# A change to a kernel

A Trainium2 kernel in raw Bass. Each change is traced through the code before it is run; then its result is given, and at the end why.

## The inputs

From the reference program:

~~~python
kernel_name = 'mk_xattn_ffn_d2_seqx_r8_fd53e4'
~~~

The reference program's inputs, by name, type and shape:

~~~text
x: float32 [4, 256, 256]
ctx_1024: float32 [4, 256, 128]
fside_BxSx2_0: float32 [4, 256, 2]
L0_xattn_in_proj_w: float32 [256, 128]
L0_xattn_conv_w: float32 [256, 1, 4]
L0_xattn_conv_b: float32 [256]
L0_xattn_x_proj_w: float32 [40, 256]
L0_xattn_dt_proj_w: float32 [256, 8]
L0_xattn_dt_proj_b: float32 [256]
L0_xattn_A_log: float32 [256, 16]
L0_xattn_D: float32 [256]
L0_ffn_w_gate: float32 [8, 256]
L0_ffn_w1: float32 [8, 704, 256]
L0_ffn_w2: float32 [8, 256, 704]
L0_ffn_w3: float32 [8, 704, 256]
L1_xattn_Wq: float32 [256, 256]
L1_xattn_Wkv: float32 [128, 512]
L1_xattn_Wout: float32 [256, 256]
L1_xattn_bout: float32 [256]
L1_ffn_ln_w: float32 [256]
L1_ffn_ln_b: float32 [256]
L1_ffn_W1: float32 [1024, 256]
L1_ffn_b1: float32 [1024]
L1_ffn_W2: float32 [256, 1024]
L1_ffn_b2: float32 [256]
~~~

## The kernel

This version passes the check below. Parts that the changes do not touch are left out, as marked.

~~~python
from contextlib import ExitStack
from functools import partial
import numpy as np
import concourse.bass as bass
from concourse import mybir
P = 128
B, L, H = 4, 256, 256
T = B * L
NT = T // P
CTX = 128
DI, NST, DTR, TAPS = 256, 16, 8, 4
ND = DI // P
PADL = L + TAPS - 1
E, I = 8, 704
IC = I // 2
KI = (I + P - 1) // P
SLOT_TILES = (2 * T + E * (P - 1)) // P
NHEAD, HD = 32, 8
HPU = 4
UNITS = B * NHEAD // HPU
HS = 32
F = 4 * H
BLK = 32
LUTN = 129
EPS = 1e-5
MAGIC = 12582912.0
F32, BF16, F16 = mybir.dt.float32, mybir.dt.bfloat16, mybir.dt.float16
I32, U32 = mybir.dt.int32, mybir.dt.uint32
ALU = mybir.AluOpType
ACT = mybir.ActivationFunctionType
AX = mybir.AxisListType
LOG1P = (2.00000002, 0.6666624, 0.40026449, 0.27953006, 0.28165458)
def _columns(*sizes):
    at, out = 0, {}
    for name, n in sizes:
        out[name] = (at, at + n)
        at += n
    return out, at
MIX, MIX_N = _columns(("in_proj", DI), ("x_proj_bc", ND * 96), ("x_proj_dt", ND * DTR), ("conv_w", ND * TAPS),
                      ("conv_b", ND), ("dt_b", ND), ("skip", ND), ("a_log", ND * NST))
CON, CON_N = _columns(("ident", P), ("lut", LUTN), ("lut_key", LUTN), ("expert_order", NT * E),
                      ("tile_index", SLOT_TILES + 1), ("ones", E), ("freq", NT * 8), ("rope_sign", NT * 8))
LATE, LATE_N = _columns(("wq", 2 * H), ("wkv", 2 * H), ("wout", 2 * H), ("bout", H), ("ln_w", H), ("ln_b", H),
                        ("b1", F), ("b2", H))
ROUTE, ROUTE_N = _columns(("w_gate", 2 * E), ("pos", NT * 8))
def need(eng, sem, value):
    if not isinstance(value, int) or value > 0:
        eng.wait_ge(sem, value)
def skewed(eng, count, stages):
    late = max(s for s, _ in stages)
    first = late + late % 2 + 2
    loops = (count - first) // 2
    def peeled(r):
        for s, stage in stages:
            if 0 <= r - s < count:
                stage(r - s, (r - s) % 2)
    for r in range(first):
        peeled(r)
    with eng.Fori(0, loops) as v:
        for j in range(2):
            for s, stage in stages:
                stage(v * 2 + (first + j - s), (j - s) % 2)
    for r in range(first + 2 * loops, count + late):
        peeled(r)
def build(nc, x, ctx_t, mix, dt_proj, route, w13, w2, late, ffn_w1, ffn_w2, con, con16, bc_select, ident_b, out,
          upto=4):
    routed = nc.dram_tensor("routed_rows", (SLOT_TILES * P, H), F32, kind="Internal").ap()
    expert_out = nc.dram_tensor("expert_rows", (SLOT_TILES * P, H), F32, kind="Internal").ap()
    with ExitStack() as ctx:
        def sb(name, shape, dt=F32):
            return ctx.enter_context(nc.sbuf_tensor(name, shape, dt))
        def sem(name):
            return ctx.enter_context(nc.semaphore(name))
        ps = ctx.enter_context(nc.psum_tensor("ps", [P, 8, 512], F32))
# ... lines 75 to 96 left out
        work = sb("work", [P, 8000])
        w13s = weights[:, 0:E * W13E].rearrange("p (e m k n) -> p e m k n", e=E, m=2, k=2)
        w2s = weights[:, E * W13E:].rearrange("p (e j n) -> p e j n", e=E, j=KI)
        class Carve:
            def __init__(self, base, at=0):
                self.base, self.at = base, at
            def __call__(self, n, dt=F32):
                words = n if dt in (F32, I32, U32) else (n + 1) // 2
                got = self.base[:, self.at:self.at + words]
                self.at += words
                assert self.at <= self.base.shape[1], (self.at, self.base.shape)
                return got if dt == F32 else got.bitcast(dt)
        def col(table, tensor, name, a=0, b=None):
            lo, hi = table[name]
            return tensor[:, lo + a:(hi if b is None else lo + b)]
        ident = col(CON, cons, "ident")
        ident16, before16, ones16 = (cons16[:, i * P:(i + 1) * P] for i in range(3))
        EARLY = 5
# ... lines 115 to 130 left out
        conv = c2(ND * T).rearrange("p (d t) -> p d t", d=ND)
        c3 = Carve(weights, EARLY * W13E + 16 * P + T // 2 + 3 * ND * T)
        sp_abs, sp_exp, sp_rec = (c3(ND * T) for _ in range(3))
        sp_relu = c3(ND * T)
        c3b = Carve(work, 3 * T)
        rem = c3b(T)
        sp_s, sp_s2 = sp_rec, sp_abs
        in_x, in_mix, in_misc, in_con, in_late, in_ffnw, out_done, zeroed = map(
            sem, ("in_x", "in_mix", "in_misc", "in_con", "in_late", "in_ffnw", "out_done", "zeroed"))
        in_w = sem("in_w")
        ln_stats, ln_mv, ln_sd, ln_out, ln_chain = map(sem, ("ln_stats", "ln_mv", "ln_sd", "ln_out", "ln_chain"))
        dve_step, act_step = sem("dve_step"), sem("act_step")
        zero_pad, proj_mm, proj_copied, conv_done, u_done = map(
            sem, ("zero_pad", "proj_mm", "proj_copied", "conv_done", "u_done"))
        xproj_mm, bc_top, dtl_copied, dt_mm, sp_parts, sp_sq, bc_split, dt_ready, a_ready = map(
            sem, ("xproj_mm", "bc_top", "dtl_copied", "dt_mm", "sp_parts", "sp_sq", "bc_split", "dt_ready", "a_ready"))
        b_mm, c_mm, c_copied, decay_done, drive_done, scan_done, prod_done, y_mm = map(
            sem, ("b_mm", "c_mm", "c_copied", "decay_done", "drive_done", "scan_done", "prod_done", "y_mm"))
        gate_done, gated, yt_mm, mixed = map(sem, ("gate_done", "gated", "yt_mm", "mixed"))
        xnt_mm, xnt_copied, logit_mm, picked, rank_mm, slots_ready, scattered = map(
            sem, ("xnt_mm", "xnt_copied", "logit_mm", "picked", "rank_mm", "slots_ready", "scattered"))
        wt_mm, wt_copied, wquant = map(sem, ("wt_mm", "wt_copied", "wquant"))
        row_in = [sem(f"row_in{i}") for i in range(2)]
        row_out = [sem(f"row_out{i}") for i in range(2)]
        row_mm, rowt_copied, up_mm, silu_done, h_done, ht_mm, ht_copied, down_mm, down_copied = map(
            sem, ("row_mm", "rowt_copied", "up_mm", "silu_done", "h_done", "ht_mm", "ht_copied", "down_mm",
                  "down_copied"))
        gathered = [sem(f"gathered{i}") for i in range(4)]
        combined = sem("combined")
        stack_zero, kv_mm, v_copied, roped, cast_hi, stacked, q_mm, rope_tab, sin_done = map(
            sem, ("stack_zero", "kv_mm", "v_copied", "roped", "cast_hi", "stacked", "q_mm", "rope_tab", "sin_done"))
        masked = sem("masked")
        t1_mm, t1_copied, mx_mm, mx_done, shift_done, t2_mm, t2_copied, s_mm, exp_done, v_unit = map(
            sem, ("t1_mm", "t1_copied", "mx_mm", "mx_done", "shift_done", "t2_mm", "t2_copied", "s_mm", "exp_done",
                  "v_unit"))
        pv_mm, o_copied, ot_mm, o_norm, at_mm, at_copied, wo_mm, attn_done = map(
            sem, ("pv_mm", "o_copied", "ot_mm", "o_norm", "at_mm", "at_copied", "wo_mm", "attn_done"))
        o_rec, shift_hi, fq_chain, f2_chain, hq_ready = map(
            sem, ("o_rec", "shift_hi", "fq_chain", "f2_chain", "hq_ready"))
        hq_mm, hq_copied, f1_mm, f1_done, gelu_done, fq_done, ft_mm, ft_copied, f2_mm, f2_done = map(
            sem, ("hq_mm", "hq_copied", "f1_mm", "f1_done", "gelu_done", "fq_done", "ft_mm", "ft_copied", "f2_mm",
                  "f2_done"))
        c = Carve(work)
        rt = [c(NT * E) for _ in range(12)]
        rt_lut = c(NT * LUTN)
        mask16 = c(NT * E, F16)
        small = [c(NT) for _ in range(6)]
        cum = c(4 * E)
        texp = c((SLOT_TILES + 1) * E)
        xnt_at = c.at
        xnt = c(2 * T).rearrange("p (k t) -> p k t", k=2)
        fwq = c(2 * T, BF16)
        fw_y = c(2 * T)
        fw_scr = [c(64) for _ in range(4)]
        c = Carve(work, xnt_at)
        xg = [c(H) for _ in range(2)]
        xgt = [c(2 * P) for _ in range(2)]
        silu_h = [c(I) for _ in range(2)]
        hbuf = [c(I) for _ in range(2)]
        c = Carve(work)
        ht = [c(KI * P).rearrange("p (j s) -> p j s", j=KI) for _ in range(2)]
        yrow = [c(H) for _ in range(2)]
        assert c.at <= xnt_at
# ... lines 194 to 197 left out
        late_end = c.at
        qst = c(UNITS * 2 * P, F16).rearrange("p (u t r) -> p u t r", u=UNITS, t=2)
        kst = c(UNITS * 2 * P, F16).rearrange("p (u t r) -> p u t r", u=UNITS, t=2)
        vst = c(UNITS * 2 * P).rearrange("p (u t r) -> p u t r", u=UNITS, t=2)
        rope_a = c(NT * H)
        rope_b = c(NT * H)
# ... lines 204 to 206 left out
        c = Carve(work)
        qkt = [c(4 * P, F16) for _ in range(2)]
        q2t = [c(2 * P, F16) for _ in range(2)]
        kmask = [c(HPU * L, F16).rearrange("p (j k) -> p j k", j=HPU) for _ in range(2)]
        pexp = [c(HPU * 2 * L) for _ in range(2)]
        vu = [c(2 * P).rearrange("p (t r) -> p t r", t=2) for _ in range(2)]
        ost = [c(L) for _ in range(2)]
        mx = [c(2 * HPU) for _ in range(2)]
        nml = c(2 * HPU)
        orec = c(2 * HPU)
        attn = rope_b.rearrange("p (t u r) -> p t u r", t=2, u=UNITS)
        attnt = xnt3
        c = Carve(weights, late_end)
# ... lines 220 to 236 left out
        QN = 2
        @block.sync
        def _(sp):
            sp.dma_start(ctxt[:], ctx_t).then_inc(in_mix, 16)
            sp.dma_start(mixp[:], mix).then_inc(in_mix, 16)
            sp.dma_start(dtp[0:DTR, :], dt_proj).then_inc(in_mix, 16)
            sp.dma_start(xa[:], x.rearrange("(t p) h -> p t h", p=P)).then_inc(in_x, 16)
            sp.dma_start(sel, bc_select).then_inc(in_misc, 16)
            sp.dma_start(cons[:], con).then_inc(in_con, 16)
            sp.dma_start(cons16[:], con16).then_inc(in_con, 16)
            sp.dma_start(identb[:], ident_b).then_inc(in_con, 16)
            sp.dma_start(routep[:], route).then_inc(in_con, 16)
            if upto >= 2:
                for e in range(EARLY):
                    sp.dma_start(w13s[:, e].rearrange("p m k n -> p (m k n)"), w13[e]).then_inc(in_w, 16)
                sp.wait_ge(zero_pad, 3)
                sp.dma_start(routed.rearrange("(i p) h -> p i h", p=P),
                             zrow[:].unsqueeze(1).broadcast_to([P, SLOT_TILES, H])).then_inc(zeroed, 16)
                sp.wait_ge(mixed, B)
                for m, src in enumerate((ffn_w1, ffn_w2)):
                    sp.dma_start(fw_raw[m], src).then_inc(in_ffnw, 16)
                for e in range(E):
                    sp.dma_start(w2s[:, e].rearrange("p j n -> p (j n)"), w2[e]).then_inc(in_w, 16)
                for e in range(EARLY + 2, E):
                    sp.dma_start(w13s[:, e].rearrange("p m k n -> p (m k n)"), w13[e]).then_inc(in_w, 16)
                sp.wait_ge(wquant, QN)
                for e in range(EARLY, EARLY + 2):
                    sp.dma_start(w13s[:, e].rearrange("p m k n -> p (m k n)"), w13[e]).then_inc(in_w, 16)
                sp.wait_ge(scattered, 32 * NT)
                def load_rows(i, b):
                    need(sp, row_mm, i - 1)
                    sp.dma_start(xg[b], routed[bass.ds(i * P, P), :]).then_inc(row_in[b], 16)
                def store_rows(i, b):
                    sp.wait_ge(down_copied, i + 1)
                    sp.dma_start(expert_out[bass.ds(i * P, P), :], yrow[b]).then_inc(row_out[b], 16)
                skewed(sp, SLOT_TILES, [(0, load_rows), (3, store_rows)])
            if upto >= 3:
                sp.wait_ge(down_mm, SLOT_TILES)
                sp.dma_start(late_s, late).then_inc(in_late, 16)
            if upto < 4:
                sp.wait_ge([None, mixed, combined, attn_done][upto], [None, B, NT, NT][upto])
                sp.dma_start(out.rearrange("(t p) h -> p t h", p=P), xa[:]).then_inc(out_done, 16)
                sp.wait_ge(out_done, 16)
            else:
                with sp.Fori(0, NT) as t:
                    sp.wait_ge(f2_done, t + 1)
                    sp.dma_start(out[bass.ds(t * P, P), :], xa[:, bass.ds(t, 1), :].rearrange("p a h -> p (a h)")) \
                      .then_inc(out_done, 16)
                sp.wait_ge(out_done, 16 * NT)
        @block.gpsimd
        def _(pool):
            nc.gpsimd.memset(xpad[:, :, :, 0:TAPS - 1], 0.0).then_inc(zero_pad, 1)
            nc.gpsimd.memset(bcst, 0.0).then_inc(zero_pad, 1)
            nc.gpsimd.memset(zrow[:], 0.0).then_inc(zero_pad, 1)
            def times_c(n, b):
                pool.wait_ge(c_copied, n + 1)
                for d in range(ND):
                    pool.wait_ge(scan_done, n * ND + (d + 1))
                    nc.gpsimd.tensor_tensor(state[b][d], state[b][d], crow[b], ALU.mult).then_inc(prod_done, 1)
            skewed(pool, NST, [(0, times_c)])
            if upto < 2:
                return
            pool.wait_ge(zeroed, 16)
            pool.wait_ge(slots_ready, 1)
            pool.wait_ge(ln_out, 2 * NT)
            for t in range(NT):
                for s in range(2):
                    pool.indirect_dma_start(
                        routed, bass.IndirectOffsetOnAxis(ap=slots_i[:, s, t:t + 1].bitcast(U32), axis=0),
                        xn[:, t, :], None).then_inc(scattered, 16)
            for b in range(2):
                pool.wait_ge(row_out[b], 16 * ((SLOT_TILES + 1 - b) // 2))
            pool.wait_ge(down_mm, SLOT_TILES)
            for t in range(NT):
                need(pool, combined, t - 3)
                for s in range(2):
                    pool.indirect_dma_start(
                        gat[t % 4][s], None, expert_out,
                        bass.IndirectOffsetOnAxis(ap=slots_i[:, s, t:t + 1].bitcast(U32), axis=0),
                        ).then_inc(gathered[t % 4], 16)
            if upto < 3:
                return
            nc.gpsimd.memset(kst.rearrange("p u t r -> p (u t r)").bitcast(U32), 0).then_inc(stack_zero, 1)
            nc.gpsimd.memset(vst.rearrange("p u t r -> p (u t r)").bitcast(U32), 0).then_inc(stack_zero, 1)
            nc.gpsimd.memset(qst.rearrange("p u t r -> p (u t r)").bitcast(U32), 0).then_inc(stack_zero, 1)
            pool.wait_ge(stack_zero, 3)
            nc.gpsimd.memset(kst.rearrange("p u t (j r) -> p (u t j) r", r=HS)[:, :, 24:26], 1.0) \
              .then_inc(stack_zero, 1)
            nc.gpsimd.memset(vst.rearrange("p u t (j r) -> p (u t j) r", r=HS)[:, :, 8:9], 1.0) \
              .then_inc(stack_zero, 1)
            for b in range(2):
                nc.gpsimd.memset(kmask[b].rearrange("p j k -> p (j k)").bitcast(U32), 0).then_inc(stack_zero, 1)
            pool.wait_ge(v_copied, NT)
            pool.wait_ge(stack_zero, 7)
            def copy_v(n, b):
                pool.wait_ge(masked, HPU * min(n + 3, UNITS) if isinstance(n, int) else n * HPU + 3 * HPU)
                need(pool, pv_mm, n - 1)
                nc.gpsimd.tensor_copy(vu[b], vst[:, bass.ds(n, 1)].rearrange("p a t r -> p (a t) r")) \
                  .then_inc(v_unit, 1)
            def mask_k(n, b):
                need(pool, v_unit, n - 2)
                pool.wait_ge(t1_copied, n + 1)
                for j in range(HPU):
                    need(pool, masked, n * HPU + j)
                    need(pool, s_mm, HPU * (n - 2) + (j + 1) if not isinstance(n, int) or n >= 2 else 0)
                    r = slice(j * HS, (j + 1) * HS)
                    nc.gpsimd.tensor_copy(kmask[b][r, j, :].bitcast(U32), qkt[b][r, 2 * P:4 * P].bitcast(U32)) \
                      .then_inc(masked, 1)
            skewed(pool, UNITS, [(0, mask_k), (2, copy_v)])
        @block.tensor
        def _(pe):
            mm = nc.tensor.matmul
            pe.wait_ge(in_mix, 48)
            for d in range(ND):
                for h in range(2):
                    last = mm(ps[:, 2 * d + h, :], col(MIX, mixp, "in_proj", d * P, (d + 1) * P),
                              ctxt[:, h * 512:(h + 1) * 512], start=True, stop=True)
                last.then_inc(proj_mm, 1)
            for d in range(ND):
                pe.wait_ge(u_done, d + 1)
                for h in range(2):
                    uh = u[:, d, h * 512:(h + 1) * 512]
                    mm(ps[0:96, 4 + h, :], col(MIX, mixp, "x_proj_bc", d * 96, (d + 1) * 96), uh,
                       start=(d == 0), stop=(d == ND - 1))
                    last = mm(ps[0:DTR, 6 + h, :], col(MIX, mixp, "x_proj_dt", d * DTR, (d + 1) * DTR), uh,
                              start=(d == 0), stop=(d == ND - 1))
            last.then_inc(xproj_mm, 1)
            pe.wait_ge(dtl_copied, 1)
            for d in range(ND):
                for h in range(2):
                    last = mm(ps[:, 2 * d + h, :], dtp[0:DTR, d * P:(d + 1) * P], dtl[0:DTR, h * 512:(h + 1) * 512],
                              start=True, stop=True)
                last.then_inc(dt_mm, 1)
            pe.wait_ge(sp_parts, 2 * ND)
            pe.wait_ge(bc_split, 1)
            pe.wait_ge(in_misc, 16)
            pe.wait_ge(in_con, 64)
            def spread(n, b):
                need(pe, drive_done, 2 * n)
                lhs = sel[:, bass.ds(n * P, P)]
                for h in range(2):
                    last = mm(ps[:, h, :], lhs, bcst[:, h * 512:(h + 1) * 512], start=True, stop=True)
                last.then_inc(b_mm, 1)
                need(pe, c_copied, n)
                lhs = sel[:, bass.ds(n * P + NST * P, P)]
                for h in range(2):
                    last = mm(ps[:, 2 + h, :], lhs, bcst[:, h * 512:(h + 1) * 512], start=True, stop=True)
                last.then_inc(c_mm, 1)
            def add_y(n, b):
                for d in range(ND):
                    pe.wait_ge(prod_done, n * ND + (d + 1))
                    for h in range(2):
                        last = mm(ps[:, 4 + 2 * d + h, :], ident, state[b][d][:, h * 512:(h + 1) * 512],
                                  start=isinstance(n, int) and n == 0, stop=isinstance(n, int) and n == NST - 1)
                    last.then_inc(y_mm, 1)
            skewed(pe, NST, [(0, spread), (2, add_y)])
            pe.wait_ge(gated, ND)
            for b in range(B):
# ... lines 395 to 401 left out
            def transpose_normed(dst_banks, seen):
                pe.wait_ge(ln_out, seen)
                for k in range(2):
                    for half in range(2):
                        for t in range(4):
                            last = nc.tensor.transpose(ps[:, dst_banks + 2 * k + half, t * P:(t + 1) * P],
                                                       xn[:, half * 4 + t, k * P:(k + 1) * P], ident)
                    last.then_inc(xnt_mm, 1)
            pe.wait_ge(mixed, B)
# ... lines 411 to 428 left out
            for m in range(QN):
                pe.wait_ge(wquant, m + 1)
                need(pe, wt_copied, 2 * m)
                for q in range(2):
                    for t in range(8):
                        src = fwq[:, t * H + q * P:t * H + (q + 1) * P] if m == 0 else \
                            fwq[:, q * F + t * P:q * F + (t + 1) * P]
                        last = nc.tensor.transpose(bankb[4 + q][:, t * P:(t + 1) * P], src, identb[:])
# ... lines 437 to 440 left out
            def expert_of(i):
                return pe.value_load(tile_expert[0:1, bass.ds(i, 1)], min_val=0, max_val=E - 1)
            def turn_rows(i, b):
                pe.wait_ge(row_in[b], (i // 2) * 16 + 16 if isinstance(i, int) else (i - b) * 8 + 16)
                need(pe, rowt_copied, i)
                for k in range(2):
                    last = nc.tensor.transpose(ps[:, 6, k * P:(k + 1) * P], xg[b][:, k * P:(k + 1) * P], ident)
                last.then_inc(row_mm, 1)
            def up(i, b):
                e = expert_of(i)
                pe.wait_ge(rowt_copied, i + 1)
                need(pe, h_done, i)
                for m in range(2):
                    for h in range(2):
                        for k in range(2):
                            last = mm(ps[:, 2 * m + h, 0:IC], xgt[b][:, k * P:(k + 1) * P],
                                      w13s[:, bass.ds(e, 1), m, k, h * IC:(h + 1) * IC]
                                      .rearrange("p a n -> p (a n)"), start=(k == 0), stop=(k == 1))
                    last.then_inc(up_mm, 1)
            def turn_h(i, b):
                pe.wait_ge(h_done, i + 1)
                need(pe, ht_copied, 2 * i)
                for j in range(KI):
                    w = min(P, I - j * P)
                    last = nc.tensor.transpose(ps[0:w, 4 + j // 3, (j % 3) * P:(j % 3 + 1) * P],
                                               hbuf[b][:, j * P:j * P + w], ident)
                    if j % 3 == 2:
                        last.then_inc(ht_mm, 1)
            def down(i, b):
                e = expert_of(i)
                pe.wait_ge(ht_copied, 2 * i + 2)
                need(pe, down_copied, i)
                for j in range(KI):
                    w = min(P, I - j * P)
                    last = mm(ps[:, 7, 0:H], ht[b][0:w, j, :],
                              w2s[0:w, bass.ds(e, 1), j, :].rearrange("p a n -> p (a n)"),
                              start=(j == 0), stop=(j == KI - 1))
                last.then_inc(down_mm, 1)
            skewed(pe, SLOT_TILES, [(2, turn_h), (0, turn_rows), (1, up), (2, down)])
            if upto < 3:
                return
            pe.wait_ge(in_late, 16)
            pe.wait_ge(down_copied, SLOT_TILES)
            for t in range(NT):
                last = mm(ps[:, t, :], ctxt[:, t * P:(t + 1) * P], col(LATE, late_s, "wkv"), start=True, stop=True)
                last.then_inc(kv_mm, 1)
            pe.wait_ge(roped, 1)
            transpose_normed(0, 3 * NT)
            pe.wait_ge(xnt_copied, 4)
            for t in range(NT):
                for k in range(2):
                    last = mm(ps[:, 4 + t // 2, (t % 2) * H:(t % 2 + 1) * H], xnt3[:, k, t * P:(t + 1) * P],
                              col(LATE, late_s, "wq", k * H, (k + 1) * H), start=(k == 0), stop=(k == 1))
            last.then_inc(q_mm, 1)
            pe.wait_ge(stacked, 2)
            pe.wait_ge(roped, 2)
            def turn_qk(n, b):
                need(pe, t2_copied, n - 1)
                need(pe, t1_copied, n)
                for a, st in enumerate((qst, kst)):
                    for t in range(2):
                        last = mm(ps[:, 6, (2 * a + t) * P:(2 * a + t + 1) * P],
                                  st[:, bass.ds(n, 1), t, :].rearrange("p a r -> p (a r)"), ident16,
                                  start=(a + t == 0), stop=(a + t == 3), skip_group_check=True)
                last.then_inc(t1_mm, 1)
            def row_scores(n, b, half):
                pe.wait_ge(t1_copied, n + 1)
                pe.wait_ge(masked, HPU * n + 2 * half + 2)
                need(pe, mx_done, 2 * n + half - 1)
                for t in range(2):
                    last = mm(ps[:, 2 * half + t, :], qkt[b][:, t * P:(t + 1) * P],
                              kmask[b][:, 2 * half:2 * half + 2, :].rearrange("p j k -> p (j k)"),
                              start=True, stop=True)
                last.then_inc(mx_mm, 1)
            def turn_q(n, b):
                pe.wait_ge(shift_done, n + 1)
                pe.wait_ge(t1_copied, n + 2 if not isinstance(n, int) else min(n + 2, UNITS))
                need(pe, t2_copied, n)
                for t in range(2):
                    last = mm(ps[:, 6, t * P:(t + 1) * P], qst[:, bass.ds(n, 1), t, :].rearrange("p a r -> p (a r)"),
                              ident16, start=(t == 0), stop=(t == 1), skip_group_check=True)
                last.then_inc(t2_mm, 1)
            def key_scores(n, b, half):
                pe.wait_ge(t2_copied, n + 1)
                for j in range(2 * half, 2 * half + 2):
                    need(pe, exp_done, HPU * n + (j - 1))
                    for t in range(2):
                        last = mm(ps[:, 4 + j % 2, t * L:(t + 1) * L], kmask[b][:, j, t * P:(t + 1) * P],
                                  q2t[b], start=(t == 0), stop=(t == 1), skip_group_check=True)
                    last.then_inc(s_mm, 1)
            def weigh_v(n, b):
                pe.wait_ge(exp_done, HPU * n + HPU)
                pe.wait_ge(v_unit, n + 1)
                need(pe, o_norm, n)
                for t in range(2):
                    for j in range(HPU):
                        last = mm(ps[j * HS:(j + 1) * HS, 7, 0:L], vu[b][:, t, j * HS:(j + 1) * HS],
                                  pexp[b][:, (j * 2 + t) * L:(j * 2 + t + 1) * L], start=(t == 0), stop=(t == 1),
                                  skip_group_check=True)
                last.then_inc(pv_mm, 1)
            def turn_o(n, b):
                pe.wait_ge(o_copied, n + 1)
                for t in range(2):
                    last = nc.tensor.transpose(ps[:, 7, L + t * P:L + (t + 1) * P], ost[b][:, t * P:(t + 1) * P],
                                               ident)
                last.then_inc(ot_mm, 1)
            skewed(pe, UNITS, [(2, turn_q), (1, partial(row_scores, half=0)), (4, turn_o),
                               (2, partial(key_scores, half=0)), (0, turn_qk), (1, partial(row_scores, half=1)),
                               (2, partial(key_scores, half=1)), (3, weigh_v)])
            pe.wait_ge(o_norm, UNITS)
            pe.wait_ge(mx_done, 2 * UNITS)
            for k in range(2):
                for t in range(NT):
                    last = nc.tensor.transpose(
                        ps[:, 2 * k + t // 4, (t % 4) * P:(t % 4 + 1) * P],
                        attn[:, t % 2, (t // 2) * 8 + 4 * k:(t // 2) * 8 + 4 * k + 4, :]
                        .rearrange("p u r -> p (u r)"), ident)
                last.then_inc(at_mm, 1)
            pe.wait_ge(at_copied, 2)
            for t in range(NT):
                for k in range(2):
                    last = mm(ps[:, 4 + t // 2, (t % 2) * H:(t % 2 + 1) * H], attnt[:, k, t * P:(t + 1) * P],
                              col(LATE, late_s, "wout", k * H, (k + 1) * H), start=(k == 0), stop=(k == 1))
            last.then_inc(wo_mm, 1)
            if upto < 4:
                return
            pe.wait_ge(hq_ready, 1)
            for k in range(2):
                for t in range(NT):
                    last = nc.tensor.transpose(bankb[k][:, t * P:(t + 1) * P],
                                               hqb[:, t * H + k * P:t * H + (k + 1) * P], identb[:])
                last.then_inc(hq_mm, 1)
            pe.wait_ge(hq_copied, 2)
            def widen(t, b):
                need(pe, f1_done, t - 1)
                for h in range(2):
                    for k in range(2):
                        last = mm(ps[:, 2 * b + h, :], hqt[:, k, bass.ds(t * P, P)], w1q[:, k, h * 512:(h + 1) * 512],
                                  start=(k == 0), stop=(k == 1))
                last.then_inc(f1_mm, 1)
            def turn_f(t, b):
                pe.wait_ge(fq_done, t + 1)
                need(pe, ft_copied, t - 1)
                for j in range(F // P):
                    last = nc.tensor.transpose(bankb[4 + b][:, j * P:(j + 1) * P], gq[b][:, j * P:(j + 1) * P],
                                               identb[:])
                last.then_inc(ft_mm, 1)
            def narrow(t, b):
                pe.wait_ge(ft_copied, t + 1)
                need(pe, f2_done, t - 1)
                for j in range(F // P):
                    last = mm(ps[:, 6 + b, 0:H], gqt[b][:, j, :], w2q[:, j, :], start=(j == 0),
                              stop=(j == F // P - 1))
                last.then_inc(f2_mm, 1)
            skewed(pe, NT, [(0, widen), (1, turn_f), (2, narrow)])
        @block.scalar
        def _(act):
            A = nc.scalar.activation
            ln_round = [0]
            def deviation():
                ln_round[0] += 1
                act.wait_ge(ln_mv, NT * ln_round[0])
                A(sd[:], mv[:, :, 1], ACT.Sqrt, bias=eps_t).then_inc(ln_sd, 1)
# ... lines 604 to 634 left out
            def decays(n, b):
                for d in range(ND):
                    need(act, scan_done, ND * (n - 2) + (d + 1) if not isinstance(n, int) or n >= 2 else 0)
                    A(decay[b][d], dts[:, d, :], ACT.Exp, scale=acoef[:, bass.ds(n + d * NST, 1)]) \
                        .then_inc(decay_done, 1)
            def copy_c(n, b):
                act.wait_ge(c_mm, n + 1)
                need(act, prod_done, ND * (n - 1))
                A(crow[b], ps[:, 2:4, :], ACT.Copy).then_inc(c_copied, 1)
            skewed(act, NST, [(0, decays), (0, copy_c)])
            if upto < 2:
                return
            def copy_normed(dst, bank, seen):
                for k in range(2):
                    act.wait_ge(xnt_mm, seen + k + 1)
                    A(dst[:, k, :], ps[:, bank + 2 * k:bank + 2 * k + 2, :], ACT.Copy).then_inc(xnt_copied, 1)
            deviation()
            copy_normed(xnt, 4, 0)
            for m, dst in enumerate((w1q, w2q)):
                for q in range(2):
                    act.wait_ge(wt_mm, 2 * m + q + 1)
                    if m == 0:
                        A(w1q[:, q, :], bankb[4 + q], ACT.Copy).then_inc(wt_copied, 1)
                    else:
                        A(w2q[:, :, q * P:(q + 1) * P], bankb[4 + q].rearrange("p (t r) -> p t r", r=P),
                          ACT.Copy).then_inc(wt_copied, 1)
            act.wait_ge(slots_ready, 1)
            act.wait_ge(logit_mm, 1)
            def copy_rows(i, b):
                act.wait_ge(row_mm, i + 1)
                need(act, up_mm, 2 * i - 2)
                A(xgt[b], ps[:, 6, 0:2 * P], ACT.Copy).then_inc(rowt_copied, 1)
            def silus(i, b):
                act.wait_ge(up_mm, 2 * i + 1)
                need(act, h_done, i - 1)
                A(silu_h[b].rearrange("p (h n) -> p h n", h=2), ps[:, 0:2, 0:IC], ACT.Silu).then_inc(silu_done, 1)
            def copy_ht(i, b):
                act.wait_ge(ht_mm, 2 * i + 1)
                need(act, down_mm, i - 1)
                A(ht[b][:, 0:3, :], ps[:, 4, 0:3 * P], ACT.Copy).then_inc(ht_copied, 1)
                act.wait_ge(ht_mm, 2 * i + 2)
                A(ht[b][:, 3:5, :], ps[:, 5, 0:2 * P], ACT.Copy)
                A(ht[b][0:I - 5 * P, 5, :], ps[0:I - 5 * P, 5, 2 * P:3 * P], ACT.Copy).then_inc(ht_copied, 1)
            skewed(act, SLOT_TILES, [(2, copy_ht), (0, copy_rows), (1, silus)])
            if upto < 3:
                return
            act.wait_ge(stack_zero, 5)
            for t in range(NT):
                act.wait_ge(kv_mm, t + 1)
                A(vst.rearrange("p (b g) t (j r) -> p b g t j r", b=B, r=HS)[:, t // 2, :, t % 2, :, 0:HD],
                  ps[:, t, H:2 * H].rearrange("p (g j r) -> p g j r", g=8, r=HD), ACT.Copy).then_inc(v_copied, 1)
            act.wait_ge(rope_tab, 1)
            A(ang, ang2, ACT.Sin).then_inc(sin_done, 1)
            def cast_stack(st, k):
                act.wait_ge(roped, k + 1)
                for t in range(NT):
                    dst = st.rearrange("p (b g) t (j r) -> p b g t j r", b=B, r=HS)[:, t // 2, :, t % 2]
                    src = rope_a[:, t * H:(t + 1) * H].rearrange("p (g j r) -> p g j r", g=8, r=HD)
                    second = 8 if k == 0 else 16
                    A(dst[:, :, :, 0:8], src, ACT.Copy).then_inc(cast_hi, 1)
                    A(dst[:, :, :, second:second + 8], src, ACT.Copy).then_inc(cast_hi, 1)
            cast_stack(kst, 0)
            deviation()
            copy_normed(xnt3, 0, 2)
            cast_stack(qst, 1)
            def copy_q2(n, b):
                act.wait_ge(t2_mm, n + 1)
                need(act, s_mm, HPU * (n - 1))
                A(q2t[b], ps[:, 6, 0:2 * P], ACT.Copy).then_inc(t2_copied, 1)
            def exps(n, b, half):
                need(act, pv_mm, n - 1)
                for j in range(2 * half, 2 * half + 2):
                    act.wait_ge(s_mm, HPU * n + (j + 1))
                    A(pexp[b][:, 2 * j * L:2 * (j + 1) * L], ps[:, 4 + j % 2, :], ACT.Exp,
                      scale=float(1.0 / np.sqrt(HD))).then_inc(exp_done, 1)
            def copy_qk(n, b):
                act.wait_ge(t1_mm, n + 1)
                need(act, mx_mm, 2 * (n - 1))
                need(act, masked, HPU * (n - 1))
                A(qkt[b], ps[:, 6, :], ACT.Copy).then_inc(t1_copied, 1)
            def copy_o(n, b):
                act.wait_ge(pv_mm, n + 1)
                need(act, ot_mm, n - 1)
                A(ost[b], ps[:, 7, 0:L], ACT.Copy).then_inc(o_copied, 1)
            skewed(act, UNITS, [(2, copy_q2), (4, copy_o), (2, partial(exps, half=0)), (0, copy_qk),
                                (2, partial(exps, half=1))])
            for k in range(2):
                act.wait_ge(at_mm, k + 1)
                A(attnt[:, k, :], ps[:, 2 * k:2 * k + 2, :], ACT.Copy).then_inc(at_copied, 1)
            if upto < 4:
                return
            deviation()
            deviation()
            for k in range(2):
                act.wait_ge(hq_mm, k + 1)
                A(hqt[:, k, :], bankb[k], ACT.Copy).then_inc(hq_copied, 1)
            def gelus(t, b):
                act.wait_ge(f1_done, t + 1)
                need(act, fq_done, t - 1)
                A(g1[b], f1[b], ACT.Gelu_apprx_tanh).then_inc(gelu_done, 1)
            def copy_f(t, b):
                act.wait_ge(ft_mm, t + 1)
                need(act, f2_mm, t - 1)
                A(gqt[b].rearrange("p k t -> p (k t)"), bankb[4 + b], ACT.Copy).then_inc(ft_copied, 1)
            skewed(act, NT, [(0, gelus), (1, copy_f)])
        @block.vector
        def _(dve):
            v = nc.vector
            chain = [0]
            def link(ins):
                chain[0] += 1
                ins.then_inc(ln_chain, 1)
                dve.wait_ge(ln_chain, chain[0])
            ln_round = [0]
            def layer_norm(src, dst, before_apply=None):
                ln_round[0] += 1
                k = ln_round[0]
# ... lines 752 to 796 left out
            def drives(n, b):
                dve.wait_ge(b_mm, n + 1)
                for d in range(ND):
                    if not isinstance(n, int) or n:
                        dve.wait_ge(scan_done, ND * (n - 1) + (d + 1))
                    v.tensor_tensor(drive[d], dtu[:, d, :], ps[:, 0:2, :].rearrange("p a n -> p (a n)"), ALU.mult) \
                        .then_inc(drive_done, 1)
            def scans(n, b):
                for d in range(ND):
                    need(dve, y_mm, ND * (n - 2) + (d + 1) if not isinstance(n, int) or n >= 2 else 0)
                    dve.wait_ge(drive_done, ND * n + (d + 1))
                    dve.wait_ge(decay_done, ND * n + (d + 1))
                    v.tensor_tensor_scan(state[b][d], decay[b][d], drive[d], 0.0, ALU.mult, ALU.add) \
                        .then_inc(scan_done, 1)
            skewed(dve, NST, [(0, drives), (0, scans)])
            dve.wait_ge(y_mm, ND * NST)
            dve.wait_ge(gate_done, 1)
# ... lines 814 to 831 left out
            def v3(a):
                return a.rearrange("p (t e) -> p t e", t=NT)
            def over(a):
                return a.unsqueeze(2).broadcast_to([P, NT, E])
# ... lines 836 to 876 left out
            link(v.tensor_reduce(te, tx, AX.X, ALU.add))
            v.tensor_scalar(tile_expert[:], te, float(E - 1), None, ALU.min).then_inc(slots_ready, 1)
            def mx_scales(scr, amax_in):
                am, e2, inv, sc = scr
                link(v.tensor_reduce(am, amax_in, AX.X, ALU.max, apply_absolute_value=True))
                link(v.tensor_scalar(am, am, 2.0 ** -100, None, ALU.max))
                link(v.tensor_scalar(e2.bitcast(I32), am.bitcast(I32), 0x7F800000, None, ALU.bitwise_and))
                link(v.tensor_scalar(inv.bitcast(I32), e2.bitcast(I32), -1.0, float(0x7F000000 + (6 << 23)),
                                     ALU.mult, ALU.add))
                link(v.tensor_scalar(sc, e2, 1.0 / 64, None, ALU.mult))
            def mx_quant(dst, src, y, scr, nb):
                def blocks(a):
                    return a.rearrange("p (n k) -> p n k", k=BLK)
                mx_scales(scr, blocks(src))
                _, _, inv, sc = scr
                link(v.tensor_tensor(blocks(y), blocks(src), inv.unsqueeze(2).broadcast_to([P, nb, BLK]), ALU.mult))
                link(v.tensor_scalar(y, y, MAGIC, -MAGIC, ALU.add, ALU.add))
                return v.scalar_tensor_tensor(out=blocks(dst), in0=blocks(y), scalar=127.0,
                                              in1=sc.unsqueeze(2).broadcast_to([P, nb, BLK]), op0=ALU.min,
                                              op1=ALU.mult)
            for m in range(QN):
                dve.wait_ge(in_ffnw, 16 * (m + 1) if m else 32)
                if m:
                    dve.wait_ge(wt_mm, 2 * m)
                mx_quant(fwq, fw_raw[m], fw_y, fw_scr, 64).then_inc(wquant, 1)
            dve.wait_ge(logit_mm, 1)
            def gate_h(i, b):
                dve.wait_ge(up_mm, 2 * i + 2)
                dve.wait_ge(silu_done, i + 1)
                need(dve, ht_mm, 2 * i - 2)
                v.tensor_tensor(hbuf[b].rearrange("p (h n) -> p h n", h=2),
                                silu_h[b].rearrange("p (h n) -> p h n", h=2), ps[:, 2:4, 0:IC], ALU.mult) \
                    .then_inc(h_done, 1)
            def copy_down(i, b):
                dve.wait_ge(down_mm, i + 1)
                need(dve, row_out[b], (i // 2) * 16 if isinstance(i, int) else (i - b) * 8)
                v.tensor_copy(yrow[b], ps[:, 7, 0:H]).then_inc(down_copied, 1)
            skewed(dve, SLOT_TILES, [(1, gate_h), (2, copy_down)])
            for t in range(NT):
                dve.wait_ge(gathered[t % 4], 32 * (t // 4 + 1))
# ... lines 917 to 928 left out
            link(v.scalar_tensor_tensor(out=ang2, in0=ang2, scalar=float(-2 * np.pi), in1=ang, op0=ALU.mult,
                                        op1=ALU.add))
            v.tensor_scalar(ang2, ang2, 3.1415925, -3.1415925, ALU.min, ALU.max).then_inc(rope_tab, 1)
            dve.wait_ge(sin_done, 1)
            link(v.tensor_tensor(sin8, ang[:, 0:64], col(CON, cons, "rope_sign"), ALU.mult))
            def rope(banks_of, k):
                for t in range(NT):
                    src = banks_of(t).rearrange("p (h r) -> p h r", r=HD)
                    a = rope_a[:, t * H:(t + 1) * H].rearrange("p (h r) -> p h r", r=HD)
                    b = rope_b[:, t * H:(t + 1) * H].rearrange("p (h r) -> p h r", r=HD)
                    cs = ang[:, 64 + t * 8:72 + t * 8].unsqueeze(1).broadcast_to([P, NHEAD, HD])
                    sn = sin8[:, t * 8:t * 8 + 8].unsqueeze(1).broadcast_to([P, NHEAD, HD])
                    v.tensor_tensor(a, src, cs, ALU.mult)
                    v.tensor_tensor(b[:, :, 0::2], src[:, :, 1::2], sn[:, :, 0::2], ALU.mult)
                    link(v.tensor_tensor(b[:, :, 1::2], src[:, :, 0::2], sn[:, :, 1::2], ALU.mult))
                    last = v.tensor_tensor(a, a, b, ALU.add)
                last.then_inc(roped, 1)
            def low_halves(st, k):
                for t in range(NT):
                    dst = st.rearrange("p (b g) t (j r) -> p b g t j r", b=B, r=HS)[:, t // 2, :, t % 2]
                    src = rope_a[:, t * H:(t + 1) * H].rearrange("p (g j r) -> p g j r", g=8, r=HD)
                    dve.wait_ge(cast_hi, 2 * NT * k + 2 * t + 2)
                    low = 16 if k == 0 else 8
                    last = v.tensor_tensor(dst[:, :, :, low:low + 8], src, dst[:, :, :, 0:8], ALU.subtract)
                last.then_inc(stacked, 1)
            dve.wait_ge(kv_mm, NT)
            dve.wait_ge(v_copied, NT)
            rope(lambda t: ps[:, t, 0:H], 0)
            dve.wait_ge(roped, 1)
            low_halves(kst, 0)
            layer_norm(xa, xn)
            dve.wait_ge(q_mm, 1)
            dve.wait_ge(stacked, 1)
            rope(lambda t: ps[:, 4 + t // 2, (t % 2) * H:(t % 2 + 1) * H], 1)
            dve.wait_ge(roped, 2)
            low_halves(qst, 1)
            def norm_o(n, b):
                dve.wait_ge(ot_mm, n + 1)
                need(dve, o_norm, n)
                o = ps[:, 7, L:2 * L].rearrange("p (t j r) -> p t j r", t=2, r=HS)
                r = orec.rearrange("p (t j) -> p t j", t=2)
                v.reciprocal(r, o[:, :, :, HD]).then_inc(o_rec, 1)
                dve.wait_ge(o_rec, n + 1)
                v.tensor_tensor(attn[:, :, bass.ds(n, 1), :].rearrange("p t a (j r) -> p (t a) j r", r=HD), o[:, :, :, 0:HD],
                                r.unsqueeze(3).broadcast_to([P, 2, HPU, HD]), ALU.mult).then_inc(o_norm, 1)
            def maxima(n, b, half):
                dve.wait_ge(mx_mm, 2 * n + (half + 1))
                v.tensor_reduce(mx[b].rearrange("p (t h j) -> p h t j", t=2, h=2)[:, half],
                                ps[:, 2 * half:2 * half + 2, :].rearrange("p t (j k) -> p t j k", j=2),
                                AX.X, ALU.max).then_inc(mx_done, 1)
            def shift(n, b):
                dve.wait_ge(mx_done, 2 * n + 2)
                m3 = mx[b].rearrange("p (t j) -> p t j", t=2)
                dst = qst[:, bass.ds(n, 1)].rearrange("p a t (j r) -> p (a t) j r", r=HS)
                v.tensor_scalar(dst[:, :, :, 24], m3, -1.0, None, ALU.mult).then_inc(shift_hi, 1)
                dve.wait_ge(shift_hi, n + 1)
                v.scalar_tensor_tensor(out=dst[:, :, :, 25], in0=m3, scalar=-1.0, in1=dst[:, :, :, 24],
                                       op0=ALU.mult, op1=ALU.subtract).then_inc(shift_done, 1)
            skewed(dve, UNITS, [(1, partial(maxima, half=0)), (4, norm_o), (1, partial(maxima, half=1)), (1, shift)])
            dve.wait_ge(wo_mm, 1)
            for t in range(NT):
                link(v.tensor_tensor(xa[:, t, :], xa[:, t, :], ps[:, 4 + t // 2, (t % 2) * H:(t % 2 + 1) * H],
                                     ALU.add))
                v.tensor_tensor(xa[:, t, :], xa[:, t, :], col(LATE, late_s, "bout"), ALU.add).then_inc(attn_done, 1)
            if upto < 4:
                return
            dve.wait_ge(attn_done, NT)
            layer_norm(xa, xb)
            dve.wait_ge(ln_out, 4 * NT)
            hn3 = hn.rearrange("p (t h) -> p t h", t=NT)
            layer_norm(xb, hn3)
            dve.wait_ge(ln_out, 5 * NT)
            link(v.tensor_tensor(hn3, hn3, col(LATE, late_s, "ln_w").unsqueeze(1).broadcast_to([P, NT, H]), ALU.mult))
            link(v.tensor_tensor(hb.rearrange("p (t h) -> p t h", t=NT), hn3,
                                 col(LATE, late_s, "ln_b").unsqueeze(1).broadcast_to([P, NT, H]), ALU.add))
            mx_quant(hqb, hb, hn, qs, NT * H // BLK).then_inc(hq_ready, 1)
            def add_b1(t, b):
                dve.wait_ge(f1_mm, t + 1)
                need(dve, gelu_done, t - 1)
                v.tensor_tensor(f1[b], ps[:, 2 * b:2 * b + 2, :].rearrange("p a n -> p (a n)"),
                                col(LATE, late_s, "b1"), ALU.add).then_inc(f1_done, 1)
            def quant_f(t, b):
                am, e2, inv, sc = fs[b]
                base = t * 7
                def linked(ins, k):
                    ins.then_inc(fq_chain, 1)
                    dve.wait_ge(fq_chain, base + k)
                def blocks(a):
                    return a.rearrange("p (n k) -> p n k", k=BLK)
                def wide(a):
                    return a.unsqueeze(2).broadcast_to([P, F // BLK, BLK])
# ... lines 1020 to 1029 left out
                v.scalar_tensor_tensor(out=blocks(gq[b]), in0=blocks(gy[b]), scalar=127.0, in1=wide(sc),
                                       op0=ALU.min, op1=ALU.mult).then_inc(fq_done, 1)
            def finish(t, b):
                dve.wait_ge(f2_mm, t + 1)
                def linked(ins, k):
                    ins.then_inc(f2_chain, 1)
                    dve.wait_ge(f2_chain, t * 2 + k)
                def tile(a):
                    return a[:, bass.ds(t, 1), :].rearrange("p a h -> p (a h)")
                linked(v.tensor_tensor(f2[b], ps[:, 6 + b, 0:H], col(LATE, late_s, "b2"), ALU.add), 1)
                linked(v.tensor_tensor(r4[b], f2[b], tile(xb), ALU.add), 2)
                v.tensor_tensor(tile(xa), tile(xa), r4[b], ALU.add).then_inc(f2_done, 1)
            skewed(dve, NT, [(0, add_b1), (1, quant_f), (2, finish)])
def kernel(x, ctx_1024, fside_BxSx2_0, L0_xattn_in_proj_w, L0_xattn_conv_w, L0_xattn_conv_b, L0_xattn_x_proj_w,
           L0_xattn_dt_proj_w, L0_xattn_dt_proj_b, L0_xattn_A_log, L0_xattn_D, L0_ffn_w_gate, L0_ffn_w1, L0_ffn_w2,
# ... lines 1045 to 1049 left out
    def rows(a, n):
        a = np.asarray(a)
        return a.reshape(n, P, -1).transpose(1, 0, 2).reshape(P, -1)
    def every(a):
        return np.broadcast_to(np.asarray(a).reshape(1, -1), (P, np.asarray(a).size))
# ... lines 1055 to 1066 left out
    before = np.triu(np.ones((P, P)), 1)
    con = np.concatenate([eye, every(lut), every(key), every(np.tile(np.arange(E)[::-1], NT)),
                          every(np.arange(SLOT_TILES + 1)), np.ones((P, E)), every(np.tile(freq, NT)),
                          every(np.tile([-1.0, 1.0], NT * 4))], axis=1).astype(np.float32)
# ... lines 1071 to 1096 left out
    for name, a in given.items():
        arrays[f"in_{name}"] = np.ascontiguousarray(a)
        aps[name] = nc.dram_tensor(f"in_{name}", a.shape, mybir.dt.from_np(a.dtype), kind="ExternalInput").ap()
    aps["out"] = nc.dram_tensor("out_x", (T, H), F32, kind="ExternalOutput").ap()
# ... lines 1101 to 1104 left out
~~~

## The check

Each version is built for the chip and then run in the instruction-level simulator with its race detector on. The run must end, and the outputs must be finite and agree with the reference within bounds. A version can fail by a data race, a semaphore race, a deadlock, NaN or inf, wrong values, a read of memory that it has not written, or a refusal by the build. The simulator fills memory that was never written with NaN and refuses most reads of bytes that still belong to an earlier tile. The race detector takes semaphore waits and drains, with what follows from them, as order. Queue order serves between TensorE's matmuls and transposes, except in the row-tile case below; on another engine it does not order a compute instruction's write after an earlier compute instruction's read, whatever the distance. It also counts as data races, when nothing orders them, two engines on one PSUM bank and 32-partition quadrant, reads included; two matmuls from different row tiles of one tiling mode into one bank and quadrant; and two Pool instructions in which different Q7 cores both read or both write the same 16 partitions, the cores being counted from each operand's start partition. A wait on an engine's compute instruction covers its earlier compute instructions. Most reads of SBUF or PSUM bytes last written under another tensor's name are refused, padding included.

## Change 1, to the kernel above

~~~diff
--- before.py
+++ after.py
@@ -159,7 +159,7 @@
         combined = sem("combined")
         stack_zero, kv_mm, v_copied, roped, cast_hi, stacked, q_mm, rope_tab, sin_done = map(
             sem, ("stack_zero", "kv_mm", "v_copied", "roped", "cast_hi", "stacked", "q_mm", "rope_tab", "sin_done"))
-        masked = sem("masked")
+        masked01, masked23 = sem("masked01"), sem("masked23")
         t1_mm, t1_copied, mx_mm, mx_done, shift_done, t2_mm, t2_copied, s_mm, exp_done, v_unit = map(
             sem, ("t1_mm", "t1_copied", "mx_mm", "mx_done", "shift_done", "t2_mm", "t2_copied", "s_mm", "exp_done",
                   "v_unit"))
@@ -329,19 +329,19 @@
             pool.wait_ge(v_copied, NT)
             pool.wait_ge(stack_zero, 7)
             def copy_v(n, b):
-                pool.wait_ge(masked, HPU * min(n + 3, UNITS) if isinstance(n, int) else n * HPU + 3 * HPU)
+                pool.wait_ge(masked01, 2 * min(n + 3, UNITS) if isinstance(n, int) else n * 2 + 6)
                 need(pool, pv_mm, n - 1)
                 nc.gpsimd.tensor_copy(vu[b], vst[:, bass.ds(n, 1)].rearrange("p a t r -> p (a t) r")) \
                   .then_inc(v_unit, 1)
             def mask_k(n, b):
                 need(pool, v_unit, n - 2)
                 pool.wait_ge(t1_copied, n + 1)
-                for j in range(HPU):
-                    need(pool, masked, n * HPU + j)
+                for j in range(2):
+                    need(pool, masked01, n * 2 + j)
                     need(pool, s_mm, HPU * (n - 2) + (j + 1) if not isinstance(n, int) or n >= 2 else 0)
                     r = slice(j * HS, (j + 1) * HS)
                     nc.gpsimd.tensor_copy(kmask[b][r, j, :].bitcast(U32), qkt[b][r, 2 * P:4 * P].bitcast(U32)) \
-                      .then_inc(masked, 1)
+                      .then_inc(masked01, 1)
             skewed(pool, UNITS, [(0, mask_k), (2, copy_v)])
         @block.tensor
         def _(pe):
@@ -505,7 +505,7 @@
                 last.then_inc(t1_mm, 1)
             def row_scores(n, b, half):
                 pe.wait_ge(t1_copied, n + 1)
-                pe.wait_ge(masked, HPU * n + 2 * half + 2)
+                pe.wait_ge([masked01, masked23][half], 2 * n + 2)
                 need(pe, mx_done, 2 * n + half - 1)
                 for t in range(2):
                     last = mm(ps[:, 2 * half + t, :], qkt[b][:, t * P:(t + 1) * P],
@@ -545,7 +545,7 @@
                                                ident)
                 last.then_inc(ot_mm, 1)
             skewed(pe, UNITS, [(2, turn_q), (1, partial(row_scores, half=0)), (4, turn_o),
-                               (2, partial(key_scores, half=0)), (0, turn_qk), (1, partial(row_scores, half=1)),
+                               (0, turn_qk), (2, partial(key_scores, half=0)), (1, partial(row_scores, half=1)),
                                (2, partial(key_scores, half=1)), (3, weigh_v)])
             pe.wait_ge(o_norm, UNITS)
             pe.wait_ge(mx_done, 2 * UNITS)
@@ -701,23 +701,24 @@
                 act.wait_ge(t2_mm, n + 1)
                 need(act, s_mm, HPU * (n - 1))
                 A(q2t[b], ps[:, 6, 0:2 * P], ACT.Copy).then_inc(t2_copied, 1)
-            def exps(n, b, half):
+            def exps(n, b, heads):
                 need(act, pv_mm, n - 1)
-                for j in range(2 * half, 2 * half + 2):
+                for j in heads:
                     act.wait_ge(s_mm, HPU * n + (j + 1))
                     A(pexp[b][:, 2 * j * L:2 * (j + 1) * L], ps[:, 4 + j % 2, :], ACT.Exp,
                       scale=float(1.0 / np.sqrt(HD))).then_inc(exp_done, 1)
             def copy_qk(n, b):
                 act.wait_ge(t1_mm, n + 1)
                 need(act, mx_mm, 2 * (n - 1))
-                need(act, masked, HPU * (n - 1))
+                need(act, masked01, 2 * (n - 1))
+                need(act, masked23, 2 * (n - 1))
                 A(qkt[b], ps[:, 6, :], ACT.Copy).then_inc(t1_copied, 1)
             def copy_o(n, b):
                 act.wait_ge(pv_mm, n + 1)
                 need(act, ot_mm, n - 1)
                 A(ost[b], ps[:, 7, 0:L], ACT.Copy).then_inc(o_copied, 1)
-            skewed(act, UNITS, [(2, copy_q2), (4, copy_o), (2, partial(exps, half=0)), (0, copy_qk),
-                                (2, partial(exps, half=1))])
+            skewed(act, UNITS, [(2, copy_q2), (4, copy_o), (2, partial(exps, heads=[0])), (0, copy_qk),
+                                (2, partial(exps, heads=[1, 2, 3]))])
             for k in range(2):
                 act.wait_ge(at_mm, k + 1)
                 A(attnt[:, k, :], ps[:, 2 * k:2 * k + 2, :], ACT.Copy).then_inc(at_copied, 1)
@@ -984,7 +985,15 @@
                 dve.wait_ge(shift_hi, n + 1)
                 v.scalar_tensor_tensor(out=dst[:, :, :, 25], in0=m3, scalar=-1.0, in1=dst[:, :, :, 24],
                                        op0=ALU.mult, op1=ALU.subtract).then_inc(shift_done, 1)
-            skewed(dve, UNITS, [(1, partial(maxima, half=0)), (4, norm_o), (1, partial(maxima, half=1)), (1, shift)])
+            def mask_k(n, b):
+                dve.wait_ge(t1_copied, n + 1)
+                for j in range(2, HPU):
+                    need(dve, s_mm, HPU * (n - 2) + (j + 1) if not isinstance(n, int) or n >= 2 else 0)
+                    r = slice(j * HS, (j + 1) * HS)
+                    v.tensor_copy(kmask[b][r, j, :], qkt[b][r, 2 * P:4 * P]).then_inc(masked23, 1)
+            dve.wait_ge(stack_zero, 7)
+            skewed(dve, UNITS, [(1, partial(maxima, half=0)), (4, norm_o), (1, partial(maxima, half=1)), (1, shift),
+                                (0, mask_k)])
             dve.wait_ge(wo_mm, 1)
             for t in range(NT):
                 link(v.tensor_tensor(xa[:, t, :], xa[:, t, :], ps[:, 4 + t // 2, (t % 2) * H:(t % 2 + 1) * H],
~~~

### Trace

1. The hunks, in order.
 - `masked` becomes `masked01` and `masked23`.
 - Pool `copy_v` waits on `masked01`, 2 per unit. Pool `mask_k` keeps heads 0 and 1, touching `kmask[b]` and `qkt[b]` on partitions 0-63.
 - PE `row_scores` waits on the semaphore of its half at `2 * n + 2`.
 - PE stage order moves `turn_qk` (bank 6) ahead of `key_scores` half 0 (banks 4, 5).
 - ACT `exps` takes a head list. `copy_qk` waits on both mask semaphores. Head 1 now follows `copy_qk`.
 - DVE gains `mask_k` for heads 2 and 3 as the last stage (offset 0), and a wait on `stack_zero` 7 before the pipeline.

2. Names and counts. `masked` has no printed use left. Pool adds 2 to `masked01` per unit and DVE adds 2 to `masked23` per unit, so each ends at 64 for 32 units. Each semaphore has one incrementing engine, so no value can be met by mixed increments. One extra semaphore is needed. The printed ones number a little over a hundred against the 256 on the core, of which some are reserved.

3. Operands of the DVE copy. `kmask[b][r, j, :]` is [32, 256] fp16 and `qkt[b][r, 2 * P:4 * P]` is [32, 256] fp16, both in SBUF, starting at partition 64 or 96 together. An fp16 value survives the fp32 datapath exactly, so dropping the U32 view changes nothing. There is one tensor input, and the printed DVE instructions with two SBUF inputs start both at partition 0, so the hang of two SBUF inputs in different quadrants does not arise.

4. Are the zero parts of `kmask` ready for DVE? `stack_zero` receives 3, then 2, then 2 increments: 7. `dve.wait_ge(stack_zero, 7)` covers both memsets. Those Pool memsets sit behind the gathers, which need only `combined`, raised earlier on DVE, so this wait cannot block for ever.

5. Does PE read finished masks? `row_scores(n, half=0)` reads heads 0:2 after `masked01 >= 2n+2`; half 1 reads heads 2:4 after `masked23 >= 2n+2`. For n=0 both are 2, for n=10 both 22, for n=31 both 64. Rows outside the head's 32 partitions remain zero: Pool waited for the memsets itself, and DVE did in step 4. `key_scores(n)` runs one round later on PE, past both waits.

6. Overwriting `kmask[b]` on DVE. The readers for unit n-2 are `row_scores` half 1 and `key_scores` for head j. The wait is `HPU * (n - 2) + (j + 1)`: n=2 gives 3 and 4; n=10 gives 35 and 36. Those count exactly that head's matmul. The Trainium skill's TensorE page says matmuls complete in program order, and `row_scores(n-2)` was issued earlier, so it is covered too. DVE's own old write is ordered through PE's `masked23` wait. For n of 0 and 1 step 4 serves.

7. Overwriting `qkt[b]` on ACT. `copy_qk(n)` needs `mx_mm` 2(n-1), `masked01` 2(n-1) and `masked23` 2(n-1). At n=2 each is 2, meaning unit 0's matmul readers and all four mask copies have finished. At n=31 each is 60, units 0 through 29. Complete. The new reader's data side is closed by `dve.wait_ge(t1_copied, n + 1)`.

8. Could Pool cores collide now? Head 0 uses partitions 0-31 and head 1 uses 32-63, and counted from the start partition both fall on cores 0 and 1, whereas the memsets and `copy_v` span all cores.
 - Heads: `need(pool, masked01, n * 2 + j)` serializes them; at n=0, j=1 it waits for 1.
 - `copy_v(n)` in round n+2 follows `mask_k(n+2)`; its wait 2(n+3) is exactly all masks issued. The dynamic form `n * 2 + 6` reaches 64 at n=29, and the peeled n=30, 31 use `min` and get 64.
 - `mask_k(n)` follows `copy_v(n-3)`, and `v_unit >= n-2` covers it. Before n=3 no `copy_v` precedes.
 So the smaller counts still match the smaller set.

9. Bank 6 with `turn_qk` moved up. In round r PE issues `turn_q(r-2)`, ..., `turn_qk(r)`. The latter waits `t2_copied >= r-1`, so ACT has read unit r-2's result, and `t1_copied >= r`. Next round `turn_q(r-1)` waits `t1_copied >= r+1`. Every handover in bank 6 is waited for. Does `turn_qk` read `qst` while `shift` writes it? `shift(r)` needs maxima of unit r, whose matmul needs `t1_copied >= r+1`, hence `t1_mm`. Ordered.

10. Banks 4 and 5. Head 0 needs `exp_done` 4n-1 (previous head 2 read), head 1 needs 4n, head 2 needs 4n+1, head 3 needs 4n+2. ACT still emits exps in head order 0, 1, 2, 3 within a unit, so the counts keep their meaning. `pexp[b]` is guarded by `need(act, pv_mm, n - 1)` in both partials.

11. Deadlock question, round r.
 - PE: `turn_q(r-2)` needs `shift_done` r-1, from DVE round r-1 before its `mask_k(r-1)`. `row_scores(r-1,0)` needs Pool round r-1. `turn_o(r-4)` needs ACT `copy_o(r-4)`, behind only `copy_q2(r-2)`, whose transpose is already issued. `turn_qk(r)` needs that same `copy_q2`.
 - `key_scores(r-2)` heads 0, 1 need exps of unit r-3, from ACT round r-1. `row_scores(r-1,1)` needs `masked23 >= 2r`, from DVE `mask_k(r-1)` in round r-1.
 - That DVE stage needs `s_mm` 4(r-3)+4, issued near the end of PE round r-1, and `t1_copied >= r`, ACT round r-1. Neither needs DVE round r.
 - Head 2 needs the head 0 exp, before `copy_qk(r)`. Head 3 needs the head 1 exp, behind `copy_qk(r)`; that copy needs `turn_qk(r)`, already earlier on PE, and masks of unit r-2. This is why the stage move matters; with it the chain ends.
 - `weigh_v(r-3)` needs `norm_o(r-4)`, behind `maxima(r-1,0)`; both inputs were issued earlier in PE round r.

12. Ends. DVE round 0 is only `mask_k(0)`, needing `t1_copied` 1, which `copy_qk(0)` supplies after `turn_qk(0)`. With offset 4 the DVE loop covers rounds 6 to 31, so `mask_k` is dynamic for n=6..31 and stops; rounds 32 to 35 drain. At round 32 `row_scores(31,1)` needs 64, which was reached in round 31.

13. DVE neighbours. `maxima(n)` overwrites `mx[b]` read by `shift(n-2)`: its `mx_mm` comes from PE after `turn_q(n-1)`, which waited `shift_done >= n`. The new copies touch neither `mx` nor `orec`. Later reuse of the mask space is behind PE's score matmuls, hence behind both mask writers. The omitted allocation and tail lines are not guessed at.

14. Weighing. No fault was found. The riskiest new access is the DVE write of `kmask[b]` heads 2 and 3 while PE still scores unit n-2; the `s_mm` wait at `HPU * (n - 2) + (j + 1)` closes it. The next risk is the head 3 chain across `copy_qk`, closed by placing `turn_qk` before `key_scores`. The forecast is a pass, with residual doubt about unseen lines and register use in the longer DVE loop.

Verdict before the run: it passes the check (chance of passing: 88 in 100).

### Result

The version passed the check.

## Why change 1 passed

A near version failed with a data race:

~~~text
RaceCondition: Single-core race (core 0)
WRITE(work) without proper synchronization with prior op WRITE(work) which is Pool instruction #78, but this WRITE is only synchronized with Pool instructions through #77.
Prior Instruction I-351 :  PL Memset out=[dt.uint32@work_set+768:[[8000, 128], [1, 512]]] mode=Const constant=0  update:S[stack_zero]++1
Current Instruction I-3772 : DVE TensorCopy wait:S[t1_copied]>=1 out=[dt.float16@work_set+1026048:[[16000, 32], [1, 256]]] in=[dt.float16@work_set+1024256:[[16000, 32], [1, 256]]]  update:S[masked23]++1
~~~

From that version to this one:

~~~diff
--- before.py
+++ after.py
@@ -992,4 +992,5 @@
                     r = slice(j * HS, (j + 1) * HS)
                     v.tensor_copy(kmask[b][r, j, :], qkt[b][r, 2 * P:4 * P]).then_inc(masked23, 1)
+            dve.wait_ge(stack_zero, 7)
             skewed(dve, UNITS, [(1, partial(maxima, half=0)), (4, norm_o), (1, partial(maxima, half=1)), (1, shift),
                                 (0, mask_k)])
~~~

The easiest break was the first DVE write of heads 2 and 3 into `kmask[b]`. When Pool made those copies, its own `pool.wait_ge(stack_zero, 7)` ordered them after the zeroing memsets. The DVE copies need a wait that covers those memsets.

The near version lacked `dve.wait_ge(stack_zero, 7)`. Its message pairs I-351, a Pool memset of 512 words at word 768, with I-3772, the DVE copy at fp16 offset 1026048. Word 768 is `kmask[0]`: two `qkt` of 256 words and two `q2t` of 128 lie before it. The DVE address is partition 64 plus 2048, which is `kmask[0]`, head 2, unit 0.

`t1_copied >= 1` ordered DVE only through Pool #77. Likely this comes from `act.wait_ge(stack_zero, 5)`, as the `kmask` memsets are increments 6 and 7. The added wait covers both. The rule is the check's: semaphore waits and drains, with what follows from them, are the order. The chip page agrees that engines are synchronized only by semaphores.

Later writes are held by `need(dve, s_mm, HPU * (n - 2) + (j + 1) ...)`, and `row_scores` reads each half only after its own mask semaphore. `copy_qk` waits for both mask semaphores before reusing `qkt[b]`.

The trace in hindsight. The forecast was right. Step 4 decided it: 3 + 2 + 2 = 7 increments, and the DVE wait covers both `kmask` memsets. The near run confirms that this wait was needed.

Step 4 is false in "which need only `combined`": the gathers also follow `pool.wait_ge(down_mm, SLOT_TILES)` and the `row_out` waits. None depends on the new DVE wait.

Step 11 is false in "This is why the stage move matters", and step 14 repeats it in "closed by placing `turn_qk` before `key_scores`". Head 3 is in `key_scores` half 1, and `turn_qk` already preceded that stage in the old order. The old order with the new masks was not run.

The pass settles step 14's doubts about unseen lines and registers for the build and simulator.

To carry over. When part of a buffer's writes move to another engine, check that the new engine is ordered after all of the buffer's initializing memsets; a wait inherited through a third engine may cover only the earlier increments, here 5 of 7.
